# A change to a kernel

A Trainium2 kernel in Tile. Each change is traced through the code before it is run; then its result is given, and at the end why.

## The inputs

From the reference program:

~~~python
kernel_name = 'mk_sandwich_d1_jaxref_r8_993c89'
~~~

The reference program's inputs, by name, type and shape:

~~~text
L0_attn_hidden_states: float32 [32, 256, 128]
L0_attn_encoder_hidden_states: float32 [1, 256, 128]
L0_attn_scorer_logits: float32 [1, 256]
L0_attn_ln1_g: float32 [128]
L0_attn_ln1_b: float32 [128]
L0_attn_c_attn_w: float32 [128, 384]
L0_attn_c_attn_b: float32 [384]
L0_attn_attn_proj_w: float32 [128, 128]
L0_attn_attn_proj_b: float32 [128]
L0_attn_lnx_g: float32 [128]
L0_attn_lnx_b: float32 [128]
L0_attn_q_attn_w: float32 [128, 128]
L0_attn_q_attn_b: float32 [128]
L0_attn_x_kv_w: float32 [128, 256]
L0_attn_x_kv_b: float32 [256]
L0_attn_x_proj_w: float32 [128, 128]
L0_attn_x_proj_b: float32 [128]
L0_attn_ln2_g: float32 [128]
L0_attn_ln2_b: float32 [128]
L0_attn_fc_w: float32 [128, 512]
L0_attn_fc_b: float32 [512]
L0_attn_mlp_proj_w: float32 [512, 128]
L0_attn_mlp_proj_b: float32 [128]
L0_ffn_gate_w: float32 [128, 8]
L0_ffn_gate_b: float32 [8]
L0_ffn_sw1: float32 [1, 128, 256]
L0_ffn_sb1: float32 [1, 256]
L0_ffn_sw2: float32 [1, 128, 128]
L0_ffn_sb2: float32 [1, 128]
L0_ffn_rw1: float32 [8, 128, 256]
L0_ffn_rb1: float32 [8, 256]
L0_ffn_rw2: float32 [8, 128, 128]
L0_ffn_rb2: float32 [8, 128]
~~~

## The kernel

This version passes the check below. Parts that the changes do not touch are left out, as marked.

~~~python
from contextlib import ExitStack
import concourse.bass as bass
import concourse.tile as tile
from concourse import mybir
from concourse._compat import with_exitstack
from concourse.masks import make_identity
F32 = mybir.dt.float32
BF16 = mybir.dt.bfloat16
AF = mybir.ActivationFunctionType
ALU = mybir.AluOpType
AX = mybir.AxisListType
PSUM = bass.MemoryType.PSUM
P = 128
D = 128
S = 256
NH = 16
HD = 8
NG = 4
NJ = 4
FF = 512
NE = 8
EPS = 1e-5
SCALE = HD ** -0.5
NEG = -1e30
LAG = 13
V_BUFS = 4
QK_BUFS = 4
AHEAD = 7
COLS = ["ln1_g", "ln1_b", "lnx_g", "lnx_b", "ln2_g", "ln2_b", "bq", "bk", "bqx", "bkx", "bv", "bvx"]
C_FC = len(COLS)
C_B1 = C_FC + FF // P
NCOL = C_B1 + 2 * (NE + 1)
R_BO, R_BOX, R_BM, R_SC = 0, D, 2 * D, 3 * D
R_GB = R_SC + S
NROW = R_GB + NE
@with_exitstack
def transformer_moe_kernel(ctx: ExitStack, tc: tile.TileContext, ins, out: bass.AP):
    nc = tc.nc
    x_in = ins["x"]
    NT = x_in.shape[0] // P
    NB = NT // 2
    const = ctx.enter_context(tc.tile_pool(name="const", bufs=1))
    h_all = const.tile([P, NT, D], F32, name="h_all")
    xv = x_in.rearrange("(n p) d -> p n d", p=P)
# ... lines 45 to 61 stand in the diff
    def row(at, n):
        return rows[:, at : at + n]
    ident = const.tile([P, P], F32, name="ident")
    make_identity(nc, ident)
    ident_b = const.tile([P, P], BF16, name="ident_b")
# ... lines 67 to 122 stand in the diff
        mv = pool.tile([P, n, 2], F32, tag=f"mv{tag}", name="mv")
        for i, s in enumerate(srcs):
            nc.vector.bn_stats(st[:, i, :], s)
            nc.vector.bn_aggr(mv[:, i, :], st[:, i, :])
        return mv
    def rsqrt(pool, mv, mul, add, tag):
        n = mv.shape[1]
        r = pool.tile([P, n], F32, tag=f"r{tag}", name="r")
        nc.gpsimd.tensor_scalar(r, mv[:, :, 1], mul, add, ALU.mult, ALU.add)
        nc.gpsimd.tensor_tensor(r, r, nhalf[:, 0:n], ALU.pow)
        return r
    def normed(dst, src, mv, r, i):
        nc.vector.tensor_scalar(dst, src, mv[:, i, 0:1], r[:, i : i + 1], ALU.subtract, ALU.mult)
    with ExitStack() as actx:
        wk = actx.enter_context(tc.tile_pool(name="wk", bufs=3))
# ... lines 138 to 144 stand in the diff
                nc.tensor.transpose(pt[:, i * P : (i + 1) * P], s, ident)
            n = len(srcs) * P
            if g is None:
# ... lines 148 to 188 stand in the diff
            return t.rearrange("p s (j x) -> p s j x", x=41)[:, :, :, 0:n]
        def values(w, xT, dst):
            pv = bank("pv")
            for t in range(2):
                nc.tensor.matmul(pv[:, t * D : (t + 1) * D], lhsT=xT[:, t * P : (t + 1) * P], rhs=w,
                                 start=True, stop=True)
# ... lines 195 to 222 stand in the diff
            held[key] = x
        def give(key, x):
            assert held.pop(key) is x
        class Attention:
            def __init__(self, b, cross):
                self.b, self.cross = b, cross
                self.hs = [h_all[:, 2 * b + t, :] for t in range(2)]
                self.ms, self.mp, self.wts, self.avs, self.done = {}, {}, {}, {}, 0
# ... lines 231 to 236 stand in the diff
                    mv = moments(wk, self.hs, "a")
                    r = rsqrt(wk, mv, 1.0, EPS, "a")
                    for t in range(2):
                        normed(self.xn[:, t, :], self.hs[t], mv, r, t)
                else:
                    xs = [self.x[:, t, :] for t in range(2)]
                    mv = moments(wk, xs, "a")
                    r1 = rsqrt(wk, mv, 1.0, EPS, "a")
                    r2 = rsqrt(wk, mv, 1.0 + EPS, EPS * EPS, "b")
# ... lines 246 to 253 stand in the diff
                transposed([self.xn[:, 0, :], self.xn[:, 1, :]], c_of[n + "_g"], c_of[n + "_b"], self.xT)
            def projections(self):
# ... lines 256 to 274 stand in the diff
                for qb in range(2):
                    n = 4 if qb == 0 and not self.cross else 2
                    out += [(qb, range(j, j + n), gp) for j in range(0, NJ, n) for gp in range(2)]
                return out
            def maxima(self, qb, js, gp):
                nk = S if qb else (P + 2 if self.cross else P)
                n = len(js)
                if qb not in self.ms:
                    self.ms[qb] = wl.tile([P, NG, NJ], F32, tag="m", name="m")
                m = self.ms[qb]
                work, tiles = {}, []
                for g in (2 * gp, 2 * gp + 1):
                    st = slice(32 * g, 32 * g + 32)
                    t3 = bank("sc")[:, 0 : n * nk].rearrange("p (c k) -> p c k", k=nk)
                    tiles.append((g, t3))
                    todo = [(nk, t3[:, c, :], self.qs[st, j, qb * P : qb * P + P], self.kr[st, j, part, 0:nk],
                             (c, part) == (0, 0)) for c, j in enumerate(js) for part in range(3)]
                    for a in range(5 if self.cross and not qb else 4):
                        k0 = qb * P + 32 * a
                        w = min(32, nk - k0)
                        todo.append((n * w, t3[:, :, k0 : k0 + w], eye_q[self.cross][st, a, :],
                                     tri_q[st, 0:w].unsqueeze(1).to_broadcast([32, n, w]), False))
                    work[g] = todo
                def after():
                    for g, t3 in tiles:
                        nc.vector.tensor_reduce(m[:, g, js[0] : js[0] + n], t3, AX.X, ALU.max, negate=True)
                return work, after
            def split(self, qb):
                m = self.ms[qb]
                mp = self.mp[qb] = mps[self.cross, qb, self.b % 2]
                r = wk.tile([P, NG, NJ], F32, tag="mr", name="mr")
                for i in range(3):
                    p = mp[:, :, NJ * i : NJ * i + NJ]
                    nc.gpsimd.tensor_copy(p, m if i == 0 else r)
                    if i < 2:
                        nc.gpsimd.tensor_tensor(r, m if i == 0 else r, p, ALU.subtract)
            def turned_maxima(self, qb):
                if qb == 0:
                    self.mT = wl.tile([P, S], BF16, tag="mT", name="mT")
                pt = ps.tile([P, P], BF16, tag="ps", name="pt_m")
                nc.tensor.transpose(pt, self.mp[qb].rearrange("p g r -> p (g r)"), ident_b)
                nc.scalar.copy(self.mT[:, qb * P : qb * P + P], pt)
            def key_halves(self):
                out = []
                for kb in range(2):
                    n = 4 if kb and not self.cross else 2
                    out += [(kb, range(j, j + n), gp) for j in range(0, NJ, n) for gp in range(2)]
                return out
            def queries(self, kb):
                q0 = 0 if kb == 0 else (P - 2 if self.cross else P)
                return q0, S - q0
            def weights(self, kb, js, gp):
# ... lines 327 to 329 left out
                for g in (2 * gp, 2 * gp + 1):
                    st = slice(32 * g, 32 * g + 32)
                    t = bank("st")[:, 0 : n * nq]
                    t3 = t.rearrange("p (c q) -> p c q", q=nq)
                    tiles.append((g, t))
                    todo = []
                    for c, j in enumerate(js):
                        for part in range(3):
                            todo.append((nq, t3[:, c, :], self.kr[st, j, part, kb * P : kb * P + P],
                                         self.qs[st, j, q0:S], (c, part) == (0, 0)))
                        todo.append((nq, t3[:, c, :], pick[st, j, :], self.mT[st, q0:S], False))
                    for a in range(4):
                        at = 32 * a - (2 if self.cross and kb == 0 else 0)
                        skip = max(0, -at)
# ... lines 344 to 359 left out
            def weighted(self, qb):
                av = bank("av")[:, 0:S].rearrange("p (h q) -> p h q", h=2)
                todo = []
                for kb in range(2):
                    at, _ = self.queries(kb)
# ... lines 365 to 379 left out
            def back(self):
                pa = bank("pa").rearrange("p (t h r) -> p t h r", t=2, h=2)
                for t in range(2):
                    for h in range(2):
                        nc.tensor.transpose(pa[:, t, h, :], self.avs[t][:, h, :], ident)
                rec = wk.tile([P, 2, 2, NG, 2], F32, tag="rec", name="rec")
                self.a = wk.tile([P, 2, NG, NJ, HD], F32, tag="a", name="a")
                for t in range(2):
                    of = pa[:, t].rearrange("p h (s r) -> p h s r", r=32)[:, :, :, 0:18].rearrange(
                        "p h s (j x) -> p h s j x", x=9)
                    nc.vector.reciprocal(rec[:, t], of[:, :, :, :, HD])
                    nc.vector.tensor_tensor(self.a[:, t].rearrange("p s (h j) d -> p h s j d", h=2), of[:, :, :, :, 0:HD],
                                            rec[:, t].unsqueeze(4).to_broadcast([P, 2, NG, 2, HD]), ALU.mult)
            def turned_back(self):
                pt = bank("pt_a")
                for t in range(2):
                    nc.tensor.transpose(pt[:, t * P : t * P + P],
                                        self.a[:, t].rearrange("p s j d -> p (s j d)"), ident)
                self.aT = wk.tile([P, S], F32, tag="aT", name="aT")
                nc.scalar.copy(self.aT, pt[:, 0:S])
            def joined(self):
                po = bank("po")
                for t in range(2):
                    nc.tensor.matmul(po[:, t * D : t * D + D], lhsT=self.aT[:, t * P : t * P + P],
                                     rhs=wox if self.cross else wo, start=True, stop=True)
                nc.vector.tensor_tensor(h_all[:, 2 * self.b : 2 * self.b + 2, :],
                                        po[:, 0 : 2 * D].rearrange("p (t d) -> p t d", t=2),
                                        h_all[:, 2 * self.b : 2 * self.b + 2, :], ALU.add)
        def issue(*works):
            todo = {}
            for w in works:
                for g, t in w.items():
                    todo.setdefault(g, []).extend(t)
            done = dict.fromkeys(todo, 0)
            while todo:
                g = min(todo, key=lambda g: done[g])
                cost, dst, lhsT, rhs, start = todo[g].pop(0)
                done[g] += cost + 8
                nc.tensor.matmul(dst, lhsT=lhsT, rhs=rhs, start=start, stop=False, skip_group_check=True)
                if not todo[g]:
                    del todo[g]
        pairs = [(Attention(b, False), Attention(b, True)) for b in range(NB)]
        extra, filled = {}, {}
        def on(step, f, *args):
            extra.setdefault(step, []).append((f, args))
        def full(step, cost, f, *args):
            e = step + step % 2
            if filled.get(e, 0) + cost > 1.9 and filled.get(e + 2, 0) < filled.get(e, 0):
                e += 2
            filled[e] = filled.get(e, 0) + cost
            on(e, f, *args)
            return e
        by_query, by_key, first, free = {}, {}, {}, {}
        at = begun = ended = 0
        cross = True
        while ended < NB:
            ready = ended < begun and first[ended] <= at
            cross = begun == NB or (ready and not cross) or begun - ended == AHEAD
            if cross:
                x = pairs[ended][1]
                at = max(at, first[ended])
                ended += 1
            else:
                x = pairs[begun][0]
                begun += 1
            at = max(at, *(free.get((x.cross, what, x.b % n), at) for what, n in (("qk", QK_BUFS), ("v", V_BUFS))))
            at += at % 2
            halves, keys = x.query_halves(), x.key_halves()
            s = at
            at += len(halves)
# ... lines 450 to 455 stand in the diff
            if not x.cross:
                full(e + 2, 0.55, x.values)
            for i, h in enumerate(halves):
                by_query[s + i] = (x, h)
            for qb in range(2):
                last = s + max(i for i, h in enumerate(halves) if h[0] == qb)
                on(last + 1, x.split, qb)
                e = full(last + 3, 0.13, x.turned_maxima, qb)
                assert e < s + LAG
            for i, h in enumerate(keys):
                by_key[s + LAG + i] = (x, h)
            end = s + LAG + len(keys)
            free[x.cross, "qk", x.b % QK_BUFS] = end + 14
            half = end if x.cross else s + LAG + sum(h[0] == 0 for h in keys)
            e = full(half + 1, 1.2 if x.cross else 0.9, x.weighted, 0)
            e = full(max(e, end + 1), 1.8, x.weighted, 1)
            free[x.cross, "v", x.b % V_BUFS] = e + 12
            e = full(e + 2, 0.5, x.back)
# ... lines 474 to 479 stand in the diff
                works = []
                for t in (s, s + 1):
                    works += [x.maxima(*h) for x, h in [by_query[t]]] if t in by_query else []
                    works += [x.weights(*h) for x, h in [by_key[t]]] if t in by_key else []
                issue(*[w for w, _ in works])
                for _, after in works:
                    after()
                for f, args in sorted(extra.get(s, []) + extra.get(s + 1, []),
                                      key=lambda e: e[0].__name__ == "weighted"):
                    f(*args)
# ... lines 490 to 503 stand in the diff
    nc.sync.dma_start(out=w1[:, NE, :], in_=ins["sw1"])
    nc.sync.dma_start(out=w2[:, 0:NE, :], in_=ins["rw2"].rearrange("e f d -> f e d"))
    nc.sync.dma_start(out=w2[:, NE, :], in_=ins["sw2"])
    xnT = h_all.rearrange("p n d -> p (n d)")
    lg = late.tile([P, NT, NE], F32, name="lg")
    CH = 4
    NCH = NT // CH
    cwp = late.tile([P, NT, 32], BF16, name="cwp")
    nc.gpsimd.memset(cwp, 0.0)
    nc.gpsimd.memset(cwp[:, :, 3 * NE : 3 * NE + 1], 1.0)
    rank = late.tile([P, NE], F32, name="rank")
    for e in range(NE):
        nc.gpsimd.memset(rank[:, e : e + 1], float(NE - e))
    sel_e = late.tile([P, NE], F32, name="sel_e")
    nc.vector.tensor_reduce(
        sel_e, ident.rearrange("p (t r) -> p r t", r=32)[:, 0:NE, :], AX.X, ALU.add)
    for i in range(1, 3):
        more = late.tile([P, NE], F32, name=f"sel_{i}")
        nc.vector.tensor_reduce(
            more, ident.rearrange("p (t r) -> p r t", r=32)[:, NE * i : NE * i + NE, :], AX.X, ALU.add)
        nc.vector.tensor_tensor(sel_e, sel_e, more, ALU.add)
    sel = late.tile([P, NE, P], BF16, name="sel")
    nc.vector.tensor_copy(sel, sel_e.unsqueeze(2).to_broadcast([P, NE, P]))
    bias2 = late.tile([P, D], F32, name="bias2")
    nc.gpsimd.memset(bias2, 0.0)
    for t in range(4):
        for i in range(3):
            at = 32 * t + NE * i
            nc.sync.dma_start(out=bias2[at : at + NE, :], in_=ins["rb2"])
        nc.sync.dma_start(out=bias2[32 * t + 3 * NE : 32 * t + 3 * NE + 1, :], in_=ins["sb2"])
    bias3 = late.tile([P, 3, D], BF16, name="bias3")
    def in_parts(eng, dst, src):
        for i in range(3):
            eng.tensor_copy(dst[i], src)
            if i < 2:
                eng.tensor_tensor(src, src, dst[i], ALU.subtract)
    in_parts(nc.gpsimd, [bias3[:, i, :] for i in range(3)], bias2)
    GC = 4
    def choose(pool, k):
        n = GC * CH
        t0 = k * n
        def big_t(name):
            return pool.tile([P, n, NE], F32, tag=name, name=name)
        def small_t(name):
            return pool.tile([P, n], F32, tag=name, name=name)
        def bc(a):
            return a.unsqueeze(2).to_broadcast([P, n, NE])
        rank_b = rank.unsqueeze(1).to_broadcast([P, n, NE])
        def first_of(src, mx, name):
            at = big_t(f"at{name}")
            nc.vector.tensor_tensor(at, src, bc(mx), ALU.is_equal)
            nc.vector.tensor_tensor(at, at, rank_b, ALU.mult)
            top = small_t(f"top{name}")
            nc.vector.tensor_reduce(top, at, AX.X, ALU.max)
            one = big_t(f"one{name}")
            nc.vector.tensor_tensor(one, at, bc(top), ALU.is_equal)
            return one
        l = lg[:, t0 : t0 + n, :]
        mx1 = small_t("mx1")
        nc.vector.tensor_reduce(mx1, l, AX.X, ALU.max)
# ... lines 564 to 586 stand in the diff
            nc.gpsimd.tensor_scalar(s, s, -1.0, None, ALU.mult)
            return s
        def tiles_of(t):
            return [t[:, i, :] for i in range(CH)]
        class Chunk:
            def __init__(self, c):
                self.c = c
                self.sl = slice(c * CH, c * CH + CH)
                self.hs = h_all[:, self.sl, :]
                self.xs = x_all[:, self.sl, :]
            def wide(self, name, bufs):
                return wk.tile([P, CH, D], F32, tag=name, name=name, bufs=bufs)
            def stats_in(self):
                mv = moments(wk, tiles_of(self.hs), "a")
                self.r = rsqrt(wk, mv, 1.0, EPS, "a")
                self.s = shift(mv, self.r, "a")
                self.xn = self.wide("xn", 2)
            def norm_in(self, i):
                nc.scalar.activation(self.xn[:, i, :], self.hs[:, i, :], AF.Identity,
                                     bias=self.s[:, i : i + 1], scale=self.r[:, i : i + 1])
            def residual(self):
                self.h3 = self.wide("h3", 6)
                nc.gpsimd.tensor_tensor(self.h3, self.hs, row(R_BM, D).unsqueeze(1).to_broadcast([P, CH, D]), ALU.add)
            def turned(self):
                pt = bank("pt")
                for i in range(CH):
                    nc.tensor.transpose(pt[:, i * P : (i + 1) * P], self.xn[:, i, :], ident)
                self.xT = wk.tile([P, CH * P], F32, tag="xT", name="xT")
                nc.scalar.activation(self.xT, pt, AF.Identity, bias=c_of["ln2_b"], scale=c_of["ln2_g"])
            def up(self, f):
                if f == 0:
                    self.g = gp_.tile([P, FF // P, CH * P], F32, tag="g", name="g")
                pf = bank("pf")
                nc.tensor.matmul(pf, lhsT=wfc[:, f * P : (f + 1) * P], rhs=self.xT, start=True, stop=True)
                nc.scalar.activation(self.g[:, f, :], pf, AF.Gelu_apprx_tanh, bias=col(C_FC + f))
            def down(self):
                po = bank("po").rearrange("p (i d) -> p i d", d=D)
                for i in range(CH):
                    for f in range(FF // P):
                        nc.tensor.matmul(po[:, i, :], lhsT=self.g[:, f, i * P : (i + 1) * P], rhs=wmlp[:, f, :],
                                         start=f == 0, stop=f == FF // P - 1)
                nc.vector.tensor_tensor(self.h3, po, self.h3, ALU.add)
                mv = moments(wk, tiles_of(self.h3), "b")
                self.r = rsqrt(wk, mv, 1.0, EPS, "b")
                self.s = shift(mv, self.r, "b")
            def norm_out(self, i):
                nc.scalar.activation(self.h3[:, i, :], self.h3[:, i, :], AF.Identity,
                                     bias=self.s[:, i : i + 1], scale=self.r[:, i : i + 1])
            def add(self):
                nc.gpsimd.tensor_tensor(self.xs, self.xs, self.h3, ALU.add)
            def stats_again(self):
                self.mv = moments(wk, tiles_of(self.xs), "c")
                self.r = rsqrt(wk, self.mv, 1.0, EPS, "c")
            def norm_again(self):
                self.xm = self.wide("xm", 2)
                for i in range(CH):
                    normed(self.xm[:, i, :], self.xs[:, i, :], self.mv, self.r, i)
            def turned_again(self):
                pt = bank("pt")
                for i in range(CH):
                    nc.tensor.transpose(pt[:, i * P : (i + 1) * P], self.xm[:, i, :], ident)
                nc.scalar.copy(xnT[:, self.c * CH * P : (self.c + 1) * CH * P], pt)
            def gate(self):
                pg = bank("pg")[:, 0 : CH * NE].rearrange("p (i e) -> p i e", e=NE)
                for i in range(CH):
                    t = self.c * CH + i
                    nc.tensor.matmul(pg[:, i, :], lhsT=xnT[:, t * P : (t + 1) * P], rhs=wgate, start=True, stop=True)
                nc.vector.tensor_tensor(
                    lg[:, self.sl, :], pg, row(R_GB, NE).unsqueeze(1).to_broadcast([P, CH, NE]), ALU.add)
        pieces = [(7, "norm_again"), (0, "stats_in")]
        for f in range(FF // P):
            pieces += [(3, "up", f), (1, "norm_in", f)]
        pieces += [(1, "residual"), (2, "turned"), (6, "stats_again"), (7, "turned_again")]
# ... lines 660 to 674 stand in the diff
    def experts(c):
        rhs = xnT[:, c * CH * P : (c + 1) * CH * P]
        pw = ps.tile([P, P], BF16, tag="ps", name="pw")
        nc.tensor.transpose(pw, cwp[:, c * CH : (c + 1) * CH, :].rearrange("p t r -> p (t r)"), ident_b)
        cwd = wk.tile([P, CH, P], BF16, tag="cwd", name="cwd")
        nc.vector.tensor_tensor(
            cwd, pw.unsqueeze(1).to_broadcast([P, CH, P]),
            div32.unsqueeze(2).to_broadcast([P, CH, P]), ALU.mult)
        h = hp.tile([P, NE + 1, CH * P], F32, tag="h", name="h")
        for e in range(NE + 1):
            pa = bank("pa")
            pb = bank("pb")
            nc.tensor.matmul(pa, lhsT=w1[:, e, 0:D], rhs=rhs, start=True, stop=True)
            nc.tensor.matmul(pb, lhsT=w1[:, e, D : 2 * D], rhs=rhs, start=True, stop=True)
            sa = wk.tile([P, CH * P], F32, tag="sa", name="sa")
            nc.scalar.activation(sa, pa, AF.Silu, bias=col(C_B1 + 2 * e))
            nc.vector.scalar_tensor_tensor(h[:, e, :], pb, col(C_B1 + 2 * e + 1), sa, ALU.add, ALU.mult)
            if e < NE:
                pc = bank("pc")
                nc.tensor.matmul(pc, lhsT=sel[:, e, :], rhs=cwd.rearrange("p t q -> p (t q)"),
                                 start=True, stop=True)
                nc.vector.tensor_tensor(h[:, e, :], h[:, e, :], pc, ALU.mult)
        yield
        po = bank("po").rearrange("p (i d) -> p i d", d=D)
        for i in range(CH):
            for e in range(NE + 1):
                nc.tensor.matmul(po[:, i, :], lhsT=h[:, e, i * P : (i + 1) * P], rhs=w2[:, e, :],
                                 start=e == 0, stop=False)
            for j in range(3):
                nc.tensor.matmul(po[:, i, :], lhsT=cwd[:, i, :], rhs=bias3[:, j, :], start=False, stop=j == 2)
        mv = moments(wk, [po[:, i, :] for i in range(CH)], "d")
        r = rsqrt(wk, mv, 1.0, EPS, "d")
        y = wk.tile([P, CH, D], F32, tag="y", name="y")
        for i in range(CH):
# ... lines 709 to 717 stand in the diff
def kernel(**inputs):
    import numpy as np
    import concourse.bacc as bacc
    from concourse.bass_utils import run_bass_kernel_spmd
    a = {k.replace("L0_attn_", "").replace("L0_ffn_", ""): np.asarray(v) for k, v in inputs.items()}
    shape = a["hidden_states"].shape
    def halves(b):
        return [b[..., i : i + P].reshape(-1, P) for i in range(0, b.shape[-1], P)]
    turn = np.arange(D).reshape(NG, NJ, HD).transpose(1, 0, 2).reshape(-1)
    turn_w = {"c_attn": 2, "q_attn": 1, "x_kv": 1}
    for n, k in turn_w.items():
        order = np.concatenate([i * D + turn for i in range(k)] + [np.arange(k * D, a[n + "_b"].shape[-1])])
# ... lines 730 to 732 left out
    named |= {"bq": qkv_b[0], "bk": qkv_b[1], "bqx": a["q_attn_b"].reshape(1, P), "bkx": kvx_b[0], "bv": qkv_b[2], "bvx": kvx_b[1]}
    packed = [named[n] for n in COLS] + halves(a["fc_b"])
    b1 = np.concatenate([a["rb1"], a["sb1"]])
    packed.append(b1.reshape(2 * (NE + 1), P))
    rows = [a["attn_proj_b"], a["x_proj_b"], a["mlp_proj_b"], a["scorer_logits"], a["gate_b"]]
    given = {
        "x": a["hidden_states"].reshape(-1, D),
        "enc": a["encoder_hidden_states"].reshape(-1, D),
        "cols": np.concatenate(packed).T,
        "rows": np.concatenate([r.reshape(-1) for r in rows]),
# ... lines 743 to 746 left out
    for n in ("c_attn_w", "attn_proj_w", "q_attn_w", "x_kv_w", "x_proj_w", "fc_w", "mlp_proj_w", "gate_w",
# ... lines 748 to 750 left out
    arrays, ins = {}, {}
    for name, v in given.items():
        v = np.ascontiguousarray(v)
        arrays[f"in_{name}_dram"] = v
        ins[name] = nc.dram_tensor(f"in_{name}_dram", v.shape, mybir.dt.from_np(v.dtype), kind="ExternalInput").ap()
    o = nc.dram_tensor("out_dram", given["x"].shape, F32, kind="ExternalOutput").ap()
    with tile.TileContext(nc) as tc:
        transformer_moe_kernel(tc, ins, o)
    r = run_bass_kernel_spmd(nc, [arrays], core_ids=[0])
    return r.results[0]["out_dram"].reshape(shape)
~~~

## The check

Each version is built for the chip and then run in the instruction-level simulator with its race detector on. The run must end, and the outputs must be finite and agree with the reference within bounds. A version can fail by a data race, a semaphore race, a deadlock, NaN or inf, wrong values, a read of memory that it has not written, or a refusal by the build. The simulator fills memory that was never written with NaN and refuses most reads of bytes that still belong to an earlier tile. Tile gives a tile its slot at its first write; tiles of one tag take their slots in the order in which the code first writes them, while other ready work may be reordered; a deadlock over slots is found when the kernel is built. The race detector takes semaphore waits and drains, with what follows from them, as order. Queue order serves between TensorE's matmuls and transposes, except in the row-tile case below; on another engine it does not order a compute instruction's write after an earlier compute instruction's read, whatever the distance. It also counts as data races, when nothing orders them, two engines on one PSUM bank and 32-partition quadrant, reads included; two matmuls from different row tiles of one tiling mode into one bank and quadrant; and two Pool instructions in which different Q7 cores both read or both write the same 16 partitions, the cores being counted from each operand's start partition. A wait on an engine's compute instruction covers its earlier compute instructions. Most reads of SBUF or PSUM bytes last written under another tensor's name are refused, padding included.

## Change 1, to the kernel above

~~~diff
--- before.py
+++ after.py
@@ -45,17 +45,17 @@
     cols = const.tile([P, NCOL], F32, name="cols")
     nc.scalar.dma_start(out=cols, in_=ins["cols"])
     rows = const.tile([P, NROW], F32, name="rows")
-    nc.scalar.dma_start(out=rows, in_=ins["rows"].partition_broadcast(P))
     def weight(name, shape, src, eng):
         t = const.tile(shape, F32, name=name)
         eng.dma_start(out=t, in_=src)
         return t
-    wqkv = weight("wqkv", [P, 3 * D], ins["c_attn_w"], nc.sync)
+    wqkv = weight("wqkv", [P, 3 * D], ins["c_attn_w"], nc.scalar)
+    nc.scalar.dma_start(out=rows, in_=ins["rows"].partition_broadcast(P))
+    wo = weight("wo", [P, D], ins["attn_proj_w"], nc.scalar)
+    wox = weight("wox", [P, D], ins["x_proj_w"], nc.scalar)
     wkvx = weight("wkvx", [P, 2 * D], ins["x_kv_w"], nc.scalar)
     enc = weight("enc", [P, 2, D], ins["enc"].rearrange("(n p) d -> p n d", p=P), nc.scalar)
-    wo = weight("wo", [P, D], ins["attn_proj_w"], nc.sync)
     wqx = weight("wqx", [P, D], ins["q_attn_w"], nc.scalar)
-    wox = weight("wox", [P, D], ins["x_proj_w"], nc.sync)
     def col(i):
         return cols[:, i : i + 1]
     c_of = {n: col(i) for i, n in enumerate(COLS)}
@@ -67,56 +67,70 @@
     make_identity(nc, ident_b)
     nhalf = const.tile([P, 4], F32, name="nhalf")
     nc.gpsimd.memset(nhalf, -0.5)
-    def in_strips(name, shape, fill, *selects):
-        t = const.tile([P] + shape, BF16, name=name)
-        s = t[0:32]
-        nc.gpsimd.memset(s, fill)
-        for cmp, value, base, pattern, mult in selects:
-            nc.gpsimd.affine_select(out=s, in_=s, compare_op=cmp, fill=value, base=base, pattern=pattern,
-                                    channel_multiplier=mult)
-        for g in range(1, NG):
-            nc.scalar.dma_start(out=t[32 * g : 32 * g + 32], in_=s)
-        return t
-    eye = in_strips("eye", [4, P], 0.0, (ALU.not_equal, 1.0, 0, [[32, 4], [-1, P]], 1))
-    eye_q = {False: eye,
-             True: in_strips("eye_q", [5, P], 0.0, (ALU.not_equal, 1.0, -2, [[32, 5], [-1, P]], 1))}
-    tri_q = in_strips("tri_q", [32], 0.0, (ALU.is_ge, NEG, 0, [[-1, 32]], 1))
-    tri_k = in_strips("tri_k", [32], 0.0, (ALU.is_ge, NEG, 0, [[1, 32]], -1))
-    see = {cross: (ALU.is_ge, NEG, 24 + 2 * cross, [[1, S]], -8) for cross in (False, True)}
-    q_spare = {False: in_strips("q_spare", [S], 0.0, see[False]),
-               True: in_strips("q_spare_x", [S], 0.0, see[True], (ALU.not_equal, 1.0, -3, [[0, S]], 1))}
-    k_spare = in_strips("k_spare", [S], 1.0, (ALU.is_ge, 0.0, 24, [[1, S]], -8),
-                        (ALU.is_ge, 0.0, 7, [[-1, S]], 8), (ALU.not_equal, 0.0, -3, [[0, S]], 1))
+    strips = const.tile([P, 4 + 5, P], BF16, name="strips")
+    tris = const.tile([P, 2, 32], BF16, name="tris")
+    eye = strips[:, 0:4, :]
+    eye_q = {False: eye, True: strips[:, 4:9, :]}
+    tri_q, tri_k = tris[:, 0, :], tris[:, 1, :]
+    q_spare = {cross: const.tile([HD, S], BF16, name=f"q_spare{int(cross)}") for cross in (False, True)}
+    k_spare = const.tile([HD, 3, S], BF16, name="k_spare")
     parts = const.tile([1, 3, S], BF16, name="parts")
-    left = const.tile([1, S], F32, name="left")
-    nc.vector.tensor_scalar(left, rows[0:1, R_SC : R_SC + S], -3e38, None, ALU.max)
-    for i in range(3):
-        nc.vector.tensor_copy(parts[:, i, :], left)
-        if i < 2:
-            nc.vector.tensor_tensor(left, left, parts[:, i, :], ALU.subtract)
     mod32 = const.tile([P, 3 * NJ], F32, name="mod32")
-    nc.vector.tensor_reduce(
-        mod32, ident.rearrange("p (t r) -> p r t", r=32)[:, 0 : 3 * NJ, :], AX.X, ALU.add)
     div32 = const.tile([P, 4], F32, name="div32")
-    nc.vector.tensor_reduce(div32, ident.rearrange("p (t r) -> p t r", r=32), AX.X, ALU.add)
-    pick_j = const.tile([P, NJ], F32, name="pick_j")
-    nc.vector.tensor_reduce(pick_j, mod32.rearrange("p (t j) -> p j t", j=NJ), AX.X, ALU.add)
     pick = const.tile([P, NJ, P], BF16, name="pick")
-    nc.vector.tensor_copy(pick, pick_j.unsqueeze(2).to_broadcast([P, NJ, P]))
+    def spares():
+        for cross, t in q_spare.items():
+            nc.gpsimd.memset(t, 0.0)
+            nc.gpsimd.affine_select(out=t, in_=t, compare_op=ALU.is_ge, fill=NEG, base=2 * cross,
+                                    pattern=[[1, S]], channel_multiplier=-32)
+        nc.gpsimd.memset(q_spare[True][0:1], 1.0)
+        nc.gpsimd.memset(k_spare, 0.0)
+        first = k_spare[:, 0, :]
+        nc.gpsimd.memset(first, 1.0)
+        nc.gpsimd.affine_select(out=first, in_=first, compare_op=ALU.is_ge, fill=0.0, base=0,
+                                pattern=[[1, S]], channel_multiplier=-32)
+        nc.gpsimd.affine_select(out=first, in_=first, compare_op=ALU.is_ge, fill=0.0, base=31,
+                                pattern=[[-1, S]], channel_multiplier=32)
+    def diagonals():
+        nc.gpsimd.memset(strips[0:32], 0.0)
+        nc.gpsimd.memset(tris[0:32], 0.0)
+        for t, n, base in ((eye, 4, 0), (eye_q[True], 5, -2)):
+            nc.gpsimd.affine_select(out=t[0:32], in_=t[0:32], compare_op=ALU.not_equal, fill=1.0, base=base,
+                                    pattern=[[32, n], [-1, P]], channel_multiplier=1)
+        for t, m in ((tri_q, 1), (tri_k, -1)):
+            nc.gpsimd.affine_select(out=t[0:32], in_=t[0:32], compare_op=ALU.is_ge, fill=NEG, base=0,
+                                    pattern=[[-m, 32]], channel_multiplier=m)
+        for t in (strips, tris):
+            for g in range(1, NG):
+                nc.scalar.dma_start(out=t[32 * g : 32 * g + 32], in_=t[0:32])
+    def logit_parts():
+        left = const.tile([1, S], F32, name="left")
+        nc.vector.tensor_scalar(left, rows[0:1, R_SC : R_SC + S], -3e38, None, ALU.max)
+        for i in range(3):
+            nc.vector.tensor_copy(parts[:, i, :], left)
+            if i < 2:
+                nc.vector.tensor_tensor(left, left, parts[:, i, :], ALU.subtract)
+    def picks():
+        nc.vector.tensor_reduce(
+            mod32, ident.rearrange("p (t r) -> p r t", r=32)[:, 0 : 3 * NJ, :], AX.X, ALU.add)
+        nc.vector.tensor_reduce(div32, ident.rearrange("p (t r) -> p t r", r=32), AX.X, ALU.add)
+        pick_j = const.tile([P, NJ], F32, name="pick_j")
+        nc.vector.tensor_reduce(pick_j, mod32.rearrange("p (t j) -> p j t", j=NJ), AX.X, ALU.add)
+        nc.vector.tensor_copy(pick, pick_j.unsqueeze(2).to_broadcast([P, NJ, P]))
     bqs = const.tile([P, 2], F32, name="bqs")
     nc.vector.tensor_scalar(bqs[:, 0:1], c_of["bq"], SCALE, None, ALU.mult)
     nc.vector.tensor_scalar(bqs[:, 1:2], c_of["bqx"], SCALE, None, ALU.mult)
     ps = ctx.enter_context(tc.tile_pool(name="ps", bufs=8, space=PSUM))
     def bank(name):
         return ps.tile([P, 512], F32, tag="ps", name=name)
-    out_bias = {}
-    for cross, name, w, at in ((False, "bv", wo, R_BO), (True, "bvx", wox, R_BOX)):
-        wide = const.tile([P, P], F32, name=f"{name}_wide")
-        nc.vector.tensor_copy(wide, c_of[name].to_broadcast([P, P]))
-        pb = bank("pb")
-        nc.tensor.matmul(pb[:, 0:D], lhsT=wide, rhs=w, start=True, stop=True)
-        t = out_bias[cross] = const.tile([P, D], F32, name=f"{name}_out")
-        nc.vector.tensor_tensor(t, pb[:, 0:D], row(at, D), ALU.add)
+    out_bias = {cross: const.tile([P, 1, D], F32, name=f"out_bias{int(cross)}") for cross in (False, True)}
+    def out_biases():
+        for cross, name, w, at in ((False, "bv", wo, R_BO), (True, "bvx", wox, R_BOX)):
+            wide = const.tile([P, P], F32, name=f"{name}_wide")
+            nc.vector.tensor_copy(wide, c_of[name].to_broadcast([P, P]))
+            pb = bank("pb")
+            nc.tensor.matmul(pb[:, 0:D], lhsT=wide, rhs=w, start=True, stop=True)
+            nc.vector.tensor_tensor(out_bias[cross][:, 0, :], pb[:, 0:D], row(at, D), ALU.add)
     def moments(pool, srcs, tag):
         n = len(srcs)
         st = pool.tile([P, n, 6], F32, tag=f"st{tag}", name="st")
@@ -138,7 +152,7 @@
         wl = actx.enter_context(tc.tile_pool(name="wl", bufs=5))
         wtp = actx.enter_context(tc.tile_pool(name="wtp", bufs=22))
         kx = actx.enter_context(tc.tile_pool(name="kx", bufs=1))
-        dram = actx.enter_context(tc.tile_pool(name="dram", bufs=3, space=bass.MemoryType.DRAM))
+        dram = actx.enter_context(tc.tile_pool(name="dram", bufs=1, space=bass.MemoryType.DRAM))
         def transposed(srcs, g, b, dst):
             pt = bank("pt_x")
             for i, s in enumerate(srcs):
@@ -148,41 +162,49 @@
                 nc.scalar.copy(dst, pt[:, 0:n])
             else:
                 nc.scalar.activation(dst, pt[:, 0:n], AF.Identity, bias=b, scale=g)
+        def query_rows(name):
+            return dram.tile([NJ, 32, 4, S], BF16, name=name)
+        def key_rows(name):
+            return dram.tile([NJ, 32, 4, 3, S], BF16, name=name)
+        q_rows = {cross: [query_rows(f"q{int(cross)}{i}") for i in range(QK_BUFS)] for cross in (False, True)}
+        k_rows = [key_rows(f"k{i}") for i in range(QK_BUFS)]
+        kx_rows = key_rows("kx")
+        def fill_spare(d, src):
+            n = len(src.shape) - 1
+            if n == 1:
+                to = d.rearrange("c (g d) i t -> d (c g) i t", d=HD)[:, :, 3, :]
+                nc.sync.dma_start(out=to, in_=src.unsqueeze(1).to_broadcast([HD, NJ * NG, S]))
+            else:
+                to = d.rearrange("c (g d) i j t -> d (c g) i (j t)", d=HD)[:, :, 3, :]
+                nc.sync.dma_start(out=to, in_=src.rearrange("d j t -> d (j t)").unsqueeze(1).to_broadcast([HD, NJ * NG, 3 * S]))
         def projected(*todo):
             n = len(todo)
             pq = bank("pq")
-            for i, (w, xT, _, _) in enumerate(todo):
+            for i, (w, xT, _, _, _) in enumerate(todo):
                 nc.tensor.matmul(pq[:, i * S : i * S + S], lhsT=w, rhs=xT, start=True, stop=True)
             x = wk.tile([P, n, S], F32, tag="qk", name="qk", bufs=2)
-            for i, (_, _, bias, scale) in enumerate(todo):
+            for i, (_, _, bias, scale, _) in enumerate(todo):
                 nc.scalar.activation(x[:, i, :], pq[:, i * S : i * S + S], AF.Identity, bias=bias, scale=scale)
             p = wk.tile([P, n, 3, S], BF16, tag="qkp", name="qkp", bufs=2)
             nc.gpsimd.tensor_copy(p[:, :, 0, :], x)
             nc.gpsimd.tensor_tensor(x, x, p[:, :, 0, :], ALU.subtract)
             nc.gpsimd.tensor_copy(p[:, :, 1, :], x)
             nc.gpsimd.tensor_tensor(p[:, :, 2, :], x, p[:, :, 1, :], ALU.subtract)
-            d = dram.tile([32, NJ, n, 3, S], BF16, tag="qkd", name="qkd")
-            for c in range(NJ):
-                nc.sync.dma_start(out=d[:, c], in_=p[32 * c : 32 * c + 32])
-            return d
+            for i, (_, _, _, _, d) in enumerate(todo):
+                if len(d.shape) == 4:
+                    nc.sync.dma_start(out=d.rearrange("c m i t -> (c m) i t")[:, 0:3, :], in_=p[:, i])
+                else:
+                    nc.sync.dma_start(
+                        out=d.rearrange("c m i j t -> (c m) i (j t)")[:, 0:3, :],
+                        in_=p[:, i].rearrange("p j t -> p (j t)").unsqueeze(1).to_broadcast([P, 3, 3 * S]))
         def load_queries(t, d):
-            for i in range(3):
-                nc.sync.dma_start(out=t[i::4], in_=d[:, :, 0, i, :])
-        def load_keys(t, d, i_k):
-            for i in range(3):
-                nc.sync.dma_start(out=t[i::4].rearrange("m c j t -> m c (j t)"), in_=d[:, :, i_k].rearrange("m c j t -> m c (j t)"))
-        def query_strips(name, cross):
-            t = kx.tile([P, NJ, S], BF16, name=name)
-            nc.vector.tensor_copy(t, q_spare[cross].unsqueeze(1).to_broadcast([P, NJ, S]))
-            return t
-        def key_strips(name):
-            t = kx.tile([P, NJ, 3, S], BF16, name=name)
-            nc.vector.memset(t, 0.0)
-            nc.vector.tensor_copy(t[:, :, 0, :], k_spare.unsqueeze(1).to_broadcast([P, NJ, S]))
-            return t
-        qs = {cross: [query_strips(f"qs{int(cross)}{i}", cross) for i in range(QK_BUFS)]
+            nc.sync.dma_start(out=t, in_=d.rearrange("c m i t -> (m i) c t"))
+        def load_keys(t, d):
+            nc.sync.dma_start(out=t.rearrange("p c j t -> p c (j t)"), in_=d.rearrange("c m i j t -> (m i) c (j t)"))
+        qs = {cross: [kx.tile([P, NJ, S], BF16, name=f"qs{int(cross)}{i}") for i in range(QK_BUFS)]
               for cross in (False, True)}
-        krs = [key_strips(f"kr{i}") for i in range(QK_BUFS)]
+        krs = [kx.tile([P, NJ, 3, S], BF16, name=f"kr{i}") for i in range(QK_BUFS)]
+        krx = kx.tile([P, NJ, 3, S], BF16, name="krx")
         WINDOW = (0, 32, 82, 114)
         VW = 164
         def of_heads(t, n):
@@ -195,28 +217,34 @@
             for t in range(2):
                 nc.scalar.copy(of_heads(dst[:, t], HD),
                                pv[:, t * D : (t + 1) * D].rearrange("p (s j d) -> p s j d", j=NJ, d=HD))
-        v_pads = []
-        for i in range(V_BUFS + 1):
-            t = kx.tile([P, 2, NG, VW], F32, name=f"vpad{i}")
+        v_pads = [kx.tile([P, 2, NG, VW], F32, name=f"vpad{i}") for i in range(V_BUFS)]
+        v_cross = kx.tile([P, 2, NG, VW], F32, name="vpadx")
+        def value_frame(t):
             nc.vector.memset(t, 0.0)
             for kb in range(2):
                 nc.vector.memset(of_heads(t[:, kb], HD + 1)[:, :, :, HD : HD + 1], 1.0)
-            v_pads.append(t)
-        v_cross = v_pads.pop()
         mps = {}
         for cross in (False, True):
             for qb in range(2):
                 for i in range(2):
-                    t = mps[cross, qb, i] = kx.tile([P, NG, 32], BF16, name=f"mparts{int(cross)}{qb}{i}")
-                    nc.gpsimd.memset(t, 0.0)
-        encT = wk.tile([P, S], F32, tag="xT", name="encT")
-        transposed([enc[:, 0, :], enc[:, 1, :]], None, None, encT)
-        krx = key_strips("krx")
-        for g in range(NG):
-            for c in range(NJ):
-                nc.scalar.dma_start(out=krx[32 * g + 3 : 32 * g + 4, c], in_=parts)
-        load_keys(krx, projected((wkvx[:, 0:D], encT, c_of["bkx"], 1.0)), 0)
-        values(wkvx[:, D : 2 * D], encT, v_cross)
+                    mps[cross, qb, i] = kx.tile([P, NG, 32], BF16, name=f"mparts{int(cross)}{qb}{i}")
+        def max_frames(cross):
+            for qb in range(2):
+                for i in range(2):
+                    nc.gpsimd.memset(mps[cross, qb, i], 0.0)
+        encT = kx.tile([P, S], F32, name="encT")
+        def encoder_rows():
+            fill_spare(kx_rows, k_spare)
+            to = kx_rows.rearrange("c (g d) i j t -> d (c g) i (j t)", d=HD)[0:1, :, 3, :]
+            nc.sync.dma_start(out=to, in_=parts.rearrange("d j t -> d (j t)").unsqueeze(1).to_broadcast([1, NJ * NG, 3 * S]))
+        def encoder_turned():
+            transposed([enc[:, 0, :], enc[:, 1, :]], None, None, encT)
+        def encoder_keys():
+            projected((wkvx[:, 0:D], encT, c_of["bkx"], 1.0, kx_rows))
+            load_keys(krx, kx_rows)
+        def encoder_values():
+            value_frame(v_cross)
+            values(wkvx[:, D : 2 * D], encT, v_cross)
         held = {}
         def take(key, x):
             assert key not in held, key
@@ -231,6 +259,11 @@
             def load(self):
                 self.x = wl.tile([P, 2, D], F32, tag="x", name="x")
                 nc.sync.dma_start(out=self.x, in_=xv[:, 2 * self.b : 2 * self.b + 2, :])
+            def spares(self):
+                i = self.b % QK_BUFS
+                fill_spare(q_rows[self.cross][i], q_spare[self.cross])
+                if not self.cross:
+                    fill_spare(k_rows[i], k_spare)
             def normed_in(self):
                 self.xn = wk.tile([P, 2, D], F32, tag="xn", name="xn")
                 if self.cross:
@@ -246,8 +279,9 @@
                     for t in range(2):
                         normed(self.xn[:, t, :], xs[t], mv, r2, t)
                         normed(self.hs[t], xs[t], mv, r1, t)
-                for t in range(2):
-                    nc.gpsimd.tensor_tensor(self.hs[t], self.hs[t], out_bias[self.cross], ALU.add)
+            def biased(self):
+                h = h_all[:, 2 * self.b : 2 * self.b + 2, :]
+                nc.gpsimd.tensor_tensor(h, h, out_bias[self.cross].to_broadcast([P, 2, D]), ALU.add)
             def turned(self):
                 self.xT = wk.tile([P, S], F32, tag="xT", name="xT")
                 n = "lnx" if self.cross else "ln1"
@@ -256,19 +290,23 @@
                 i = self.b % QK_BUFS
                 take(("qs", self.cross, i), self)
                 self.qs = qs[self.cross][i]
+                dq = q_rows[self.cross][i]
                 if self.cross:
-                    load_queries(self.qs, projected((wqx, self.xT, bqs[:, 1:2], SCALE)))
+                    projected((wqx, self.xT, bqs[:, 1:2], SCALE, dq))
+                    load_queries(self.qs, dq)
                     self.kr, self.vp = krx, v_cross
                     return
                 take(("kr", i), self)
                 self.kr = krs[i]
-                d = projected((wqkv[:, 0:D], self.xT, bqs[:, 0:1], SCALE),
-                              (wqkv[:, D : 2 * D], self.xT, c_of["bk"], 1.0))
-                load_queries(self.qs, d)
-                load_keys(self.kr, d, 1)
+                projected((wqkv[:, 0:D], self.xT, bqs[:, 0:1], SCALE, dq),
+                          (wqkv[:, D : 2 * D], self.xT, c_of["bk"], 1.0, k_rows[i]))
+                load_queries(self.qs, dq)
+                load_keys(self.kr, k_rows[i])
             def values(self):
                 take(("v", self.b % V_BUFS), self)
                 self.vp = v_pads[self.b % V_BUFS]
+                if self.b < V_BUFS:
+                    value_frame(self.vp)
                 values(wqkv[:, 2 * D : 3 * D], self.xT, self.vp)
             def query_halves(self):
                 out = []
@@ -450,6 +488,9 @@
             if not x.cross:
                 on(s - 22, x.load)
             on(s - 18, x.normed_in)
+            if x.b < QK_BUFS:
+                on(s - 17, x.spares)
+            on(s - 2, x.biased)
             e = full(s - 14, 0.35, x.turned)
             e = full(e + 2, 0.5 if x.cross else 0.9, x.projections)
             assert e <= s - 8, (e, s)
@@ -474,6 +515,17 @@
             e = full(e + 2, 0.25, x.turned_back)
             e = full(e + 2, 0.6, x.joined)
             first[x.b] = e + 20
+        on(-18, spares)
+        on(-15, diagonals)
+        on(-13, max_frames, False)
+        on(-11, picks)
+        on(-9, out_biases)
+        full(-5, 0.5, encoder_turned)
+        on(-5, logit_parts)
+        on(-4, encoder_rows)
+        full(-2, 0.5, encoder_keys)
+        full(0, 0.5, encoder_values)
+        on(2, max_frames, True)
         with tc.manual_schedule(engines={mybir.EngineType.PE}):
             s = min(extra) // 2 * 2 - 1
             while s <= max(extra):
@@ -490,14 +542,14 @@
                 s += 2
     late = ctx.enter_context(tc.tile_pool(name="late", bufs=1))
     x_all = late.tile([P, NT, D], F32, name="x_all")
+    wfc = late.tile([P, FF], F32, name="wfc")
+    nc.sync.dma_start(out=wfc, in_=ins["fc_w"])
+    wmlp = late.tile([P, FF // P, D], F32, name="wmlp")
+    nc.sync.dma_start(out=wmlp, in_=ins["mlp_proj_w"].rearrange("(c p) d -> p c d", p=P))
+    wgate = late.tile([P, NE], F32, name="wgate")
+    nc.sync.dma_start(out=wgate, in_=ins["gate_w"])
     for i in range(0, NT, 8):
         nc.sync.dma_start(out=x_all[:, i : i + 8, :], in_=xv[:, i : i + 8, :])
-    wfc = late.tile([P, FF], F32, name="wfc")
-    nc.scalar.dma_start(out=wfc, in_=ins["fc_w"])
-    wmlp = late.tile([P, FF // P, D], F32, name="wmlp")
-    nc.scalar.dma_start(out=wmlp, in_=ins["mlp_proj_w"].rearrange("(c p) d -> p c d", p=P))
-    wgate = late.tile([P, NE], F32, name="wgate")
-    nc.scalar.dma_start(out=wgate, in_=ins["gate_w"])
     w1 = late.tile([P, NE + 1, 2 * D], F32, name="w1")
     w2 = late.tile([P, NE + 1, D], F32, name="w2")
     nc.sync.dma_start(out=w1[:, 0:NE, :], in_=ins["rw1"].rearrange("e d f -> d e f"))
@@ -564,23 +616,28 @@
         pr = big_t("pr")
         nc.vector.tensor_tensor(pr, l, bc(mx1), ALU.subtract)
         nc.scalar.activation(pr, pr, AF.Exp)
+        yield
         den = small_t("den")
         nc.vector.tensor_reduce(den, pr, AX.X, ALU.add)
         nc.vector.reciprocal(den, den)
         nc.vector.tensor_tensor(pr, pr, bc(den), ALU.mult)
+        yield
         one1 = first_of(l, mx1, "1")
+        yield
         rest = big_t("rest")
         nc.vector.scalar_tensor_tensor(rest, one1, NEG, l, ALU.mult, ALU.add)
         mx2 = small_t("mx2")
         nc.vector.tensor_reduce(mx2, rest, AX.X, ALU.max)
+        yield
         one2 = first_of(rest, mx2, "2")
         nc.vector.tensor_tensor(one1, one1, one2, ALU.add)
         nc.vector.tensor_tensor(pr, pr, one1, ALU.mult)
+        yield
         in_parts(nc.vector, [cwp[:, t0 : t0 + n, NE * i : NE * i + NE] for i in range(3)], pr)
+    ch_ = ctx.enter_context(tc.tile_pool(name="choose", bufs=1))
     with ExitStack() as mctx:
         wk = mctx.enter_context(tc.tile_pool(name="wkm", bufs=3))
         gp_ = mctx.enter_context(tc.tile_pool(name="gelu", bufs=3))
-        ch_ = mctx.enter_context(tc.tile_pool(name="choose", bufs=1))
         def shift(mv, r, tag):
             s = wk.tile([P, CH], F32, tag=f"s{tag}", name="s")
             nc.gpsimd.tensor_tensor(s, mv[:, :, 0], r, ALU.mult)
@@ -660,15 +717,15 @@
         pieces += [(5, "norm_out", i) for i in range(CH)]
         pieces += [(5, "add"), (4, "down"), (8, "gate")]
         chunks = [Chunk(c) for c in range(NCH)]
+        chosen = [choose(ch_, k) for k in range(NCH // GC)]
         E = mybir.EngineType
         with tc.manual_schedule(engines={E.PE, E.Activation, E.DVE, E.Pool}):
             for s in range(NCH + 8):
                 for at, piece, *args in pieces:
                     if 0 <= s - at < NCH:
                         getattr(chunks[s - at], piece)(*args)
-                c = s - 8
-                if c >= 0 and c % GC == GC - 1:
-                    choose(ch_, c // GC)
+                if s >= GC + 8:
+                    next(chosen[0], None)
     hp = ctx.enter_context(tc.tile_pool(name="hp", bufs=2))
     wk = ctx.enter_context(tc.tile_pool(name="wke", bufs=3))
     ov = out.rearrange("(n p) d -> p n d", p=P)
@@ -709,9 +766,14 @@
             normed(y[:, i, :], po[:, i, :], mv, r, i)
         nc.gpsimd.tensor_tensor(y, y, x_all[:, c * CH : (c + 1) * CH, :], ALU.add)
         nc.sync.dma_start(out=ov[:, c * CH : (c + 1) * CH, :], in_=y)
+    for _ in chosen[0]:
+        pass
     running, c = [], 0
     while c < NCH or running:
         if c < NCH:
+            if c % GC == 1 and c // GC + 1 < NCH // GC:
+                for _ in chosen[c // GC + 1]:
+                    pass
             running.append(experts(c))
             c += 1
         running = [s for s in running if next(s, "end") != "end"]
~~~

### Trace

1. The hunks in order.
 - Weight loads move to the scalar queue, and `rows` loads after `wqkv`.
 - `in_strips` is replaced by `strips`, `tris`, `q_spare` [8,S] and `k_spare` [8,3,S]. The fill code becomes functions, and `out_bias` becomes [P,1,D].
 - The DRAM pool gets `bufs=1` and named tiles `q_rows`, `k_rows`, `kx_rows`. `projected`, `load_queries` and `load_keys` are rewritten; `qs`, `krs` and `krx` lose their SBUF prefill.
 - Value frames, `mps` zeroing and encoder work become functions, and `encT` moves to `kx`.
 - New methods `Attention.spares` and `biased` appear, and `values` calls `value_frame` for the first four blocks.
 - New `on`/`full` calls schedule the setup.
 - Late weights go on sync. `choose` becomes a generator with pool `ch_` opened outside `mctx`, and it is driven from both later loops.

2. Row layout. Formerly `t[i::4]` received `d[m, c, ..., i]`, so partition 4m+i held row m of group c. Now `p` has partition 32c+m, which `(c m)` writes to `d[c, m, 0:3]`, and the load `"c m i t -> (m i) c t"` gives partition 4m+i. For m=0, i=0 that is partition 0; for m=17, i=2 it is 70; for m=31, i=2 it is 126. The mapping is unchanged. Queries put part i on row i. Keys broadcast all three parts over rows i=0..2 through `to_broadcast([P, 3, 3 * S])`, as the three old loads did. Merge check: m steps 4S and i steps S with count 4; c steps 32·4S and m counts 32. Both merge.

3. Are the i=3 rows always written before a load reads them? `fill_spare` writes m=8g+d for 16 (c,g) pairs and d=0..7: 8·16 = 128 = NJ·32 rows, so all of them. It runs at `s-17` for every x with `x.b < QK_BUFS`, cross and self alike. Projections come no sooner than s-12. Block 4 reuses buffer 0, where only rows 0..2 are rewritten and row 3 persists under the same tile name. Every byte of `qs`, `krs` and `krx` is then covered by a full load, so no NaN fill remains.

4. Do the spare values match? The old strip partition was x=4d+3. The query condition 24+2·cross+t-8x becomes t+2·cross-32d, which is exactly the new base and multiplier. The key conditions 24+t-8x and 7-t+8x become t-32d and 31-t+32d: equal. Parts 1 and 2 are zero by the memset.

5. One line is gone: the old `k_spare` forced x=3 (d=0) to 0.0, while the new row d=0 holds 1.0 for t in 0..31. Does this alter a score? In self attention the query row d=0 has t >= 0 always true, so it is 0.0, and 1·0 adds nothing. Cross attention has query row 1.0 but reads only `krx`, whose d=0 row is overwritten by `parts` on `[0:1, :, 3, :]` in all 16 (c,g) places and all three parts. Both products keep their old value.

6. The second write of `kx_rows` row d=0 overlaps the first DMA. The Trainium skill's page on DMA says queue order does not order two DMAs. Both go through the same DRAM tile, whose write-after-write and read-after-write Tile tracks with semaphores. Reuse of `q_rows[...][i]` by block b+4 after the load of block b is a tracked write after read on that same tile.

7. Setup order in the stepped loop. min(extra) is -22, so s starts at -23 and runs pairs (-23,-22), ..., (-19,-18), (-17,-16). `spares` at -18 falls before the first `x.spares` at -17. `diagonals` at -15 precedes maxima at 0. `max_frames(False)` at -13 precedes split. `picks` at -11 precedes weights. `out_biases` at -9 precedes `biased` at -2. The pair (-5,-4) holds `logit_parts` from -5, then the -4 list with `encoder_rows`; the sort is stable, so `parts` is written first.

8. `full(-5, ...)` gives -4, or -2 if crowded; `full(-2, ...)` gives -2 or 0; `full(0, ...)` gives 0 or 2. If `encoder_turned` and `encoder_keys` share a step, the list keeps turned first. `encoder_keys` is later than `encoder_rows`. The first cross block starts at `first[0]`, past all of self block 0 plus 20 steps, so `krx`, `v_cross` and `max_frames(True)` at 2 are in place. These calls come after the pairing loop and cannot disturb its `assert e <= s - 8`.

9. Does moving the bias break the residual? Self: `normed` writes hs at s-18, the bias is added at s-2, and `joined` follows the end. Cross: moments read hs at s-18, s >= e+20 puts that after self `joined`, and the bias follows. The old code also read before adding. `to_broadcast([P, 2, D])` on [P,1,D] has a legal shape on Pool in SBUF.

10. Diagonals: `eye` and `eye_q` keep patterns and bases. `tri_q` with m=1 gives p-k>=0, and `tri_k` with m=-1 gives k-p>=0, as before. The zeroing precedes the selects and the DMA copies follow on tracked tiles. Pool operands start at partition 0, so each core keeps its own 16 partitions.

11. `value_frame(self.vp)` runs for b=0..3 on four distinct pads, before the copies. Later blocks rewrite only the value columns, so the ones persist. `encT` has its own slot, lasting through keys and values.

12. Generator `choose`: gates of chunks 0..3 finish at s=8..11, and `chosen[0]` starts at s=12, so `lg[:, 0:16]` is written. Any remainder is drained before the experts start. `chosen[1]` runs at c=1 and is needed at c=4; `chosen[2]` runs at c=5 for c=8; the last group starts at 4k-3. The `bufs=1` tiles are shared only by generators run one after another, so no slot cycle forms. `ch_` stays open beneath `hp`, so the pool stack is sound.

13. Space. Attention: `encT` adds 1 KiB and `k_spare` about 1 KiB. Experts: six big tiles of 512 B plus small ones, about 3.3 KiB. The attention total depends on left-out tiles, so it cannot be formed; the growth is small. PSUM keeps one tag with eight banks.

14. Forecast: no fault emerges. The riskiest new access is the whole-tile load from `q_rows`/`k_rows`, including row 3 written once. It is closed by `on(s - 17, x.spares)` for b < `QK_BUFS` together with tracked DRAM tiles. The residual risk is the unformed space total and builder handling of the new DRAM views. The version should pass.

Verdict before the run: it passes the check (chance of passing: 82 in 100).

### Result

The version passed the check.

## Why change 1 passed

A near version read memory that it had not written, or went out of bounds:

~~~text
RuntimeError: Attempt to read data for sbuf tensor q_spare0_89 (id: 20) accessed memory that's uninitialized
~~~

From that version to this one:

~~~diff
--- before.py
+++ after.py
@@ -516,5 +516,5 @@
             e = full(e + 2, 0.6, x.joined)
             first[x.b] = e + 20
-        on(-17, spares)
+        on(-18, spares)
         on(-15, diagonals)
         on(-13, max_frames, False)
~~~

The easiest place to break is the order between two calls. `spares()` fills `q_spare` and `k_spare`, and `Attention.spares` copies them into the DRAM rows through `fill_spare`. The pairing loop starts with self block 0 at s = 0, so `on(s - 17, x.spares)` puts its copy at -17. The setup calls are registered after that loop.

The near version had `on(-17, spares)`. The smallest key is -22, so the stepped loop starts at -23 and one trip covers (-17, -16). In the list for -17, `x.spares` stands first. The sort only moves `weighted` and is otherwise stable, so the DMA out of `q_spare[False]` was written before its `memset`. The tile carries `name=f"q_spare{int(cross)}"`, and the message names `q_spare0_89` as uninitialized. Tile tracks dependencies in the order the code writes them, so no wait could make that read follow the later write.

With `on(-18, spares)` the fill belongs to the trip (-19, -18), one whole trip earlier. The memsets and selects are then recorded before any `fill_spare`, and the DMA waits for them. `encoder_rows` at -4 reads `k_spare` later still. The deciding rule comes from the code and the message: a tile must be written in program order before its first read, and here list order within a trip is program order.

The trace in hindsight. The forecast was right. Step 7 decided it: it formed the trips (-19,-18) and (-17,-16) and placed `spares` at -18 before the first `x.spares` at -17. That is the order the near version lost. Step 14 named the whole-tile load as the riskiest new access, closed by `on(s - 17, x.spares)` together with the tracked DRAM tiles. That access depends on the same order, though the closing step does not mention the fill at -18. Step 13 rested on left-out tiles and an unformed space total, and step 14 left open the builder's handling of the new DRAM views. The result settles both for the build and the simulator. Chip behaviour was not run.

To carry over. When setup code becomes calls keyed to steps of a hand-made schedule, compare the step and, within one step, the registration order of each filling call with the first call that reads its tile.
